# A change to a kernel

A Trainium2 kernel in raw Bass. Each change is traced through the code before it is run; then its result is given, and at the end why.

## The inputs

The reference program's inputs, by name, type and shape:

~~~text
x: float32 [64, 64, 256]
cond_64: float32 [64, 64]
fside_16xSxS_0: float32 [16, 64, 64]
mask_BxS_bf1: bool [64, 64]
mask_BxS_bk0: bool [64, 64]
L0_cond_g_norm: float32 [256]
L0_cond_Wq: float32 [256, 1024]
L0_cond_Wkv: float32 [256, 128]
L0_cond_q_scale: float32 [64]
L0_cond_k_scale: float32 [64]
L0_cond_null_attn_bias: float32 [16]
L0_cond_w0: float32 [1, 256]
L0_cond_b0: float32 [256]
L0_cond_g0: float32 [256]
L0_cond_w1: float32 [256, 256]
L0_cond_b1: float32 [256]
L0_cond_g1: float32 [256]
L0_cond_w2: float32 [256, 16]
L0_cond_b2: float32 [16]
L0_cond_Wout: float32 [1024, 256]
L0_cond_g_out: float32 [256]
L0_ffn_W_fc: float32 [1024, 256]
L0_ffn_W_proj: float32 [256, 1024]
L1_cond_g_in: float32 [256]
L1_cond_null_attn_bias: float32 [16]
L1_cond_Wq: float32 [256, 1024]
L1_cond_Wkv: float32 [256, 128]
L1_cond_Wo: float32 [1024, 256]
L1_cond_g_out: float32 [256]
L1_ffn_g1: float32 [256]
L1_ffn_g2: float32 [256]
L1_ffn_Wq: float32 [256, 256]
L1_ffn_Wkc: float32 [64, 256]
L1_ffn_Wvc: float32 [64, 256]
L1_ffn_Wo: float32 [256, 256]
L1_ffn_Wr: float32 [8, 256]
L1_ffn_expert_bias: float32 [8]
L1_ffn_sW1: float32 [256, 256]
L1_ffn_sW2: float32 [256, 256]
L1_ffn_sW3: float32 [256, 256]
L1_ffn_eW1: float32 [8, 256, 256]
L1_ffn_eW2: float32 [8, 256, 256]
L1_ffn_eW3: float32 [8, 256, 256]
~~~

## The kernel

This version passes the check below. Parts that the changes do not touch are left out, as marked.

~~~python
from contextlib import ExitStack
import concourse.bass as bass
import numpy as np
from concourse import mybir
F32 = mybir.dt.float32
F32R = mybir.dt.float32r
BF16 = mybir.dt.bfloat16
U8 = mybir.dt.uint8
I32 = mybir.dt.int32
ALU = mybir.AluOpType
ACT = mybir.ActivationFunctionType
AX = mybir.AxisListType
P = 128
SEQS, S, D = 64, 64, 256
TILES = SEQS * S // P
KD = D // P
H, DH = 16, 64
INNER = H * DH
CH = INNER // P
KVN = 2 * DH + H
# ... lines 21 to 30 left out
QBANKS = CH // 2
PAIRS = TILES // G2
HB = 4
CB = HB * DH // P
# ... lines 35 to 49 left out
    one, mem, n = np.float32(1.0), np.float32(0.0), 0
# ... lines 51 to 55 left out
def least_with(n):
    low, high = np.float32(0.0).view(np.int32), np.float32(2.0).view(np.int32)
    while high - low > 1:
        mid = (low + high) // 2
        low, high = (low, mid) if spikes(np.int32(mid).view(np.float32)) >= n else (mid, high)
# ... lines 61 to 67 stand in the diff
        eng.wait_ge(sem, n)
def spread(t, par):
    return 32 * (t - par) + 64
def v_there(done, t):
    return 64 * ((done + t) // VV + 1)
def live(t):
    return not isinstance(t, int) or 0 <= t < TILES
# ... lines 75 to 114 left out
def build(nc, a, out):
    ctx = ExitStack()
    with ctx:
        base = -(-nc.sbuf_base // 64) * 64
        place = {}
        def region(name, nbytes, at=None):
# ... lines 121 to 125 left out
        def sb(where, name, shape, dt):
            n = int(np.prod(shape[1:])) * (1 if dt == U8 else 2 if dt == BF16 else 4)
            at, end = place[where]
            place[where][0] = at + -(-n // 32) * 32
            assert place[where][0] <= end, (where, name, place[where][0] - end)
            return nc.alloc_sbuf_tensor_at(name, shape, dt, offset=at)
        K = 1024
# ... lines 133 to 135 left out
        region("const", 12 * K)
        work = region("work", 41 * K)
# ... lines 138 to 141 left out
        region("ffn_work", 41 * K, at=work)
        region("blk_w", 32 * K, at=ffw)
        region("xf_all", 41 * K, at=work)
        assert attw == work + 41 * K
# ... lines 146 to 148 left out
        def sem(name):
            if name not in sems:
                sems[name] = ctx.enter_context(nc.semaphore(name))
            return sems[name]
# ... lines 153 to 157 left out
        psS = ctx.enter_context(nc.psum_tensor("psS", [P, 2, 512], F32))
        psT = ctx.enter_context(nc.psum_tensor("psT", [P, 2, 512], F32))
        psW = ctx.enter_context(nc.psum_tensor("psW", [P, 512], F32))
        psM = ctx.enter_context(nc.psum_tensor("psM", [P, 512], F32))
        ident = sb("const", "ident", [P, P], F32)
        rms_eps = sb("const", "rms_eps", [P, 1], F32)
        ln_eps = sb("const", "ln_eps", [P, 1], F32)
        mhalf = sb("const", "mhalf", [P, 32], F32)
        route_at = place["const"][0]
        mask_w = sb("const", "mask_w", [P, TILES, S // 4], I32)
        negmask = sb("const", "negmask", [P, TILES, S], BF16)
        assert place["const"][0] >= route_at + 6 * K
# ... lines 170 to 175 stand in the diff
        nvcol = sb("const", "nvcol", [P, 1], F32)
        nbias = sb("const", "nbias", [P, H], F32)
        ksc = sb("const", "ksc", [P, 1], F32)
        qsc = sb("const", "qsc", [P, 1], F32)
        ksrow = sb("const", "ksrow", [P, DH], F32)
        qsrow = sb("const", "qsrow", [P, DH], F32)
        tiny = sb("const", "tiny", [P, 8], F32)
        wq = [sb("attw", f"wq{i}", [P, KD, INNER], F32R) for i in range(2)]
        wkvn = [sb("attw", f"wkvn{i}", [P, KD, KVN], F32R) for i in range(2)]
        wout = [sb("attw", f"wout{i}", [P, CH, D], F32R) for i in range(2)]
        st6 = sb("const", "st6", [P, 6], F32)
        mv = [sb("const", f"mv{i}", [P, 2], F32) for i in range(2)]
        vareps = sb("const", "vareps", [P, 1], F32)
        rstd = [sb("const", f"rstd{i}", [P, 1], F32) for i in range(2)]
        kvs = sb("work", "kvs", [P, 2 * DH], F32)
        junk = sb("work", "junk", [P, DH], F32)
        kss = sb("work", "kss", [P, 1], F32)
        kmx = sb("work", "kmx", [P, 1], F32)
        qss = sb("work", "qss", [P, G2, H], F32)
        qmx = [sb("work", f"qmx{i}", [P, G2, H], F32) for i in range(2)]
# ... lines 196 to 202 stand in the diff
        vv = [sb("work", f"vv{i}", [P, 2, DH], F32) for i in range(VV)]
        kT = sb("work", "kT", [P, P], F32)
        m16 = sb("work", "m16", [P, H], F32)
        ex = [sb("work", f"ex{i}", [P, H, S + 1], F32) for i in range(2)]
        den = sb("work", "den", [P, H], F32)
        rden = sb("work", "rden", [P, H], F32)
        pn = sb("work", "pn", [P, H, S], F32)
        pT = sb("work", "pT", [P, CH, P], F32)
        oT = [sb("work", f"oT{i}", [P, CH, P], F32R) for i in range(2)]
        sqT = [sb("work", f"sqT{i}", [P, 2, QT], F32) for i in range(2)]
# ... lines 213 to 215 left out
        qT = [sb(f"qT{i}", f"qT{i}", [P, CH, QT], F32) for i in range(2)]
        xT = [[sb("xT", f"xT{i}{j}", [P, KD, QT], F32R) for j in range(2)] for i in range(2)]
        SS = 512 - G2 * CH
        wfc = [sb("ffw", f"wfc{i}", [P, KD, FF], F32R) for i in range(2)]
        wpr = [sb("ffw", f"wpr{i}", [P, FC, D], F32R) for i in range(2)]
        gout0 = sb("const", "gout0", [P, KD], F32)
# ... lines 222 to 229 left out
        up_bank = (psW[:], psM[:])
        y_bank = (psQ, psS)
# ... lines 232 to 240 left out
        g2col = sb("const", "g2col", [P, KD], F32)
        ebias = sb("const", "ebias", [P, E], F32)
# ... lines 243 to 277 left out
        logits = sb("const", "logits", [P, TILES, E], F32)
        iota8 = sb("const", "iota8", [P, E], F32)
        before_f = sb("const", "before_f", [P, P], F32)
        before = sb("const", "before", [P, P], BF16)
        ones = sb("const", "ones", [P, P], BF16)
        top_w = [sb("const", f"top_w{i}", [P, TILES], F32) for i in range(TOP_K)]
        slots = sb("const", "slots", [1, ROUTED], I32)
# ... lines 285 to 312 left out
        source = sb("const", "source", [P, ROUTED + 8], I32)
        target = sb("const", "target", [P, ROUTED], I32)
# ... lines 315 to 319 left out
        both = [nc.alloc_sbuf_tensor_at(f"both{i}", [P, G4, TOP_K, D], F32, offset=w_at + 24 * K + 8 * K * i) for i in range(GROUPS)]
# ... lines 321 to 324 left out
        lo_kvn = attw + 4 * KD * (2 * INNER + KVN)
        lo_o = attw + 4 * KD * 2 * (INNER + KVN) + 4 * CH * D
        raw_q = nc.alloc_sbuf_tensor_at("raw_q", [P, KD, INNER], F32, offset=lo_q)
        raw_kvn = nc.alloc_sbuf_tensor_at("raw_kvn", [P, KD, KVN], F32, offset=lo_kvn)
        raw_o = nc.alloc_sbuf_tensor_at("raw_o", [P, CH, D], F32, offset=lo_o)
# ... lines 330 to 337 left out
        r_w2 = sb("relpos", "r_w2", [P, KD, H], F32)
        r_rows = {n: sb("relpos", f"r_{n}", [P, D], F32) for n in ("w0", "b0", "g0", "b1", "g1")}
        r_b2 = sb("relpos", "r_b2", [H, 1], F32)
# ... lines 341 to 346 left out
        r_out = sb("relpos", "r_out", [H, P], F32)
        wn_tmp = sb("relpos", "wn_tmp", [P, H, DH], F32)
        rel_dram = nc.dram_tensor("rel_bias", (H, S, P), F32, kind="Internal").ap()
        x_dram = a["x"].rearrange("(t p) d -> p t d", p=P)
        out_dram = out.rearrange("(t p) d -> p t d", p=P)
        LAYERS = (
# ... lines 353 to 359 stand in the diff
            return n + COUNTS[name] if L["done"] else n
        def x_bank(t):
            return psT[:, t, 0:D] if t < 2 else psM[:, 0:D]
        def swapped(v):
# ... lines 364 to 366 left out
        def _(sp):
            def load_layer(L):
                ld = sem("l_loaded")
                sp.dma_start(gcol[:], a[L["g"]].rearrange("(k p) -> p k", p=P), allow_slow_non_contiguous=True).then_inc(ld, 16)
                sp.dma_start(nkb[:], a["null"][0:1, :].to_broadcast([P, DH])).then_inc(ld, 16)
                sp.dma_start(nvb[:], a["null"][1:2, :].to_broadcast([P, DH])).then_inc(ld, 16)
                for half in range(2):
                    sp.dma_start(nvcol[half * DH:(half + 1) * DH, :], a["null"][1:2, :].rearrange("o d -> d o"),
                                 allow_slow_non_contiguous=True).then_inc(ld, 16)
# ... lines 376 to 383 stand in the diff
            def load_ffn(t):
                if t == 2:
                    sp.dma_start(gout0[:], a["g_out0"].rearrange("(k p) -> p k", p=P), allow_slow_non_contiguous=True).then_inc(sem("f_loaded"), 16)
                    sp.dma_start(raw_pr[:], a["Wproj"].rearrange("(k p) n -> p k n", p=P)).then_inc(sem("f_loaded"), 16)
# ... lines 388 to 390 left out
            def load_block(t):
# ... lines 392 to 394 left out
                ld = sem("d_loaded")
                for col, name in ((g1col, "g1"), (g2col, "g2")):
                    sp.dma_start(col[:], a[name].rearrange("(k p) -> p k", p=P), allow_slow_non_contiguous=True).then_inc(ld, 16)
                sp.dma_start(gout1[:], a["g_out1"].rearrange("(o d) -> o d", o=1).to_broadcast([P, D])).then_inc(ld, 16)
                sp.dma_start(ebias[:], a["ebias"].rearrange("(o e) -> o e", o=1).to_broadcast([P, E])).then_inc(ld, 16)
                sp.dma_start(raw_bqkv[:], a["Wqkv"].rearrange("(k p) n -> p k n", p=P)).then_inc(ld, 16)
                sp.dma_start(raw_bwo[:], a["Wo"].rearrange("(k p) n -> p k n", p=P)).then_inc(ld, 16)
                sp.dma_start(bwr[:], a["Wr"].rearrange("(k p) n -> p k n", p=P)).then_inc(ld, 16)
# ... lines 403 to 414 left out
            for half in range(2):
                for row, name in ((ksc, "k_scale"), (qsc, "q_scale")):
                    sp.dma_start(row[half * DH:(half + 1) * DH, :], a[name].rearrange("(d o) -> d o", o=1),
                                 allow_slow_non_contiguous=True).then_inc(sem("l_loaded"), 16)
            for row, name in ((ksrow, "k_scale"), (qsrow, "q_scale")):
                sp.dma_start(row[:], a[name].rearrange("(o d) -> o d", o=1).to_broadcast([P, DH])).then_inc(sem("l_loaded"), 16)
            for name, key in (("w0", "rw0"), ("b0", "rb0"), ("g0", "rg0"), ("b1", "rb1"), ("g1", "rg1")):
                sp.dma_start(r_rows[name][:], a[key].rearrange("(o d) -> o d", o=1).to_broadcast([P, D])).then_inc(sem("rel_loaded"), 16)
# ... lines 423 to 427 left out
            sp.dma_start(rel_dram, r_out[:].unsqueeze(1).to_broadcast([H, S, P])).then_inc(sem("rel_stored"), 16)
            sp.wait_ge(sem("rel_stored"), 16)
            sp.dma_start(bias_t[0:S, :, :], bass.AP(rel_dram.tensor, S - 1, [[P - 1, S], [S * P, H], [1, S]])).then_inc(sem("l_braw"), 16)
            for half in range(2):
                sp.dma_start(swapped(bias_t)[:, :, half, :],
                             bass.AP(rel_dram.tensor, (1 - half) * S * P + S - 1, [[P - 1, S], [2 * S * P, CH], [1, S]])).then_inc(sem("l_braw"), 16)
            spread_v(LAYERS[0], load_ffn)
            sp.wait_ge(sem("const_pool"), CONSTANTS)
# ... lines 436 to 442 stand in the diff
                             a["fside"].rearrange("(c a) i j -> a i c j", a=2)[1 - half]).then_inc(sem("l_braw"), 16)
            spread_v(LAYERS[1], load_block)
            def load_expert(p, slot, done):
                w13 = raw_w[:, slot, 1, 0:2 * KD * D].rearrange("p (k w n) -> p k w n", k=KD, w=2)
# ... lines 447 to 491 left out
        def _(pool):
# ... lines 493 to 496 left out
            nc.gpsimd.memset(rms_eps[:], 1e-6).then_inc(c, 1)
            nc.gpsimd.iota(r_pos[:], pattern=[[0, 1]], base=S - 1, channel_multiplier=-1,
                           allow_small_or_imprecise_dtypes=True).then_inc(c, 1)
            nc.gpsimd.memset(before_f[:], 1.0).then_inc(c, 1)
# ... lines 501 to 510 stand in the diff
                                    pattern=[[-1, P]], channel_multiplier=1).then_inc(c, 1)
            def norm_root(done, t):
                if live(t):
                    pool.wait_ge(sem("t_mv"), done + t + 1)
# ... lines 515 to 528 left out
            def causal(L):
                pool.wait_ge(sem("l_braw"), nth(L, "braw", 48))
                pool.wait_ge(sem("t_rstd"), L["done"] + 4 + 1)
                if L["cosine"]:
                    pool.wait_ge(sem("t_rk"), 1)
                else:
                    pool.wait_ge(sem("f_lo"), FC * GROUPS)
                for half in range(2):
                    v = bias_t[half * S:(half + 1) * S, :, :]
                    nc.gpsimd.affine_select(out=v, in_=v, compare_op=ALU.is_ge, fill=NEG, base=0,
                                            pattern=[[0, H], [-1, S]], channel_multiplier=1).then_inc(sem("l_causal"), 1)
                pool.wait_ge(sem("l_causal"), nth(L, "causal", 2))
            rel_rstd(0)
            def attention(L, between):
                done = L["done"]
                def step(i):
                    t = i - 3
                    if live(t):
                        pool.wait_ge(sem("t_rden"), done + t + 1)
                        reach(pool, sem("t_pTp"), done + t)
# ... lines 549 to 557 stand in the diff
                                                ALU.add).then_inc(sem("t_bm"), 1)
                    t = i
                    if live(t) and L["cosine"]:
                        pool.wait_ge(sem("t_kmx"), t + 1)
# ... lines 562 to 565 left out
                    if live(t) and L["cosine"]:
                        g = t // G2
                        pool.wait_ge(sem("t_qmx"), g + 1)
                        reach(pool, sem("t_snr"), t - 1)
                        nc.gpsimd.tensor_tensor(rq[t % 2][:], qmx[g % 2][:, t % G2, :], mhalf[:, 0:H], ALU.pow).then_inc(sem("t_rq"), 1)
# ... lines 571 to 579 left out
            def ffn_norm(g):
                pool.wait_ge(sem("f_mv"), G4 * g + G4)
                nc.gpsimd.tensor_tensor(fve[:], fmv[:, :, 1], ln_eps[:].to_broadcast([P, G4]), ALU.add).then_inc(sem("f_ve"), 1)
# ... lines 583 to 609 left out
            def block_step(i, par):
                other = (par + 1) % 2
                t = i - 4
                if live(t):
                    pool.wait_ge(sem("t_rden"), BLK + t + 1)
                    reach(pool, sem("t_pTp"), BLK + t)
                    nc.gpsimd.tensor_tensor(bpn[:], be[:], brd[:].unsqueeze(2).to_broadcast([P, HB, S]), ALU.mult).then_inc(sem("t_pn"), 1)
# ... lines 617 to 661 left out
            nc.gpsimd.tensor_tensor(hot_number[:], hot_tile[:], number[:].unsqueeze(2).to_broadcast([P, TOP_K * TILES, ROUTED]),
# ... lines 663 to 678 left out
        def _(act):
            def split_hi(L):
                n = L["n"]
                act.wait_ge(sem("l_loaded"), nth(L, "loaded", LOADED[n]))
                act.wait_ge(sem("l_wn"), nth(L, "wn", KD))
                for k in range(KD):
                    nc.scalar.activation(wkvn[0][:, k, :], raw_kvn[:, k, :], ACT.Copy, scale=gcol[:, k:k + 1]).then_inc(sem("l_whi"), 1)
            def split_q_hi(k):
                nc.scalar.activation(wq[0][:, k, :], raw_q[:, k, :], ACT.Copy, scale=gcol[:, k:k + 1]).then_inc(sem("l_whi"), 1)
            def split_out_hi():
                nc.scalar.activation(wout[0][:], raw_o[:], ACT.Copy).then_inc(sem("l_whi"), 1)
# ... lines 690 to 692 left out
            def rel_transposed(k):
                act.wait_ge(sem("rel_Tp"), k + 1)
                nc.scalar.activation(r_hT[:], psW[:, 0:D], ACT.Copy).then_inc(sem("rel_T"), 1)
            def attention(L, between):
                done = L["done"]
                first_bank = QBANKS * PAIRS * (done // TILES)
                def query_bank(i, cc):
# ... lines 700 to 705 left out
                    ins = nc.scalar.activation(qT[g % 2][:, 2 * n:2 * n + 2, :].rearrange("p c q -> p (c q)"), psQ[:, cc, :], ACT.Copy)
                    if L["cosine"]:
# ... lines 708 to 710 left out
                def step(i):
                    t = i - 1
                    if live(t):
                        act.wait_ge(sem("t_kTp"), done + t + 1)
                        reach(act, sem("t_sp"), done + t)
                        nc.scalar.activation(kT[:], psM[:, 0:P], ACT.Copy, scale=ksc[:, 0:1]).then_inc(sem("t_kT"), 1)
                        if L["cosine"] and t % G2 == 0:
                            act.wait_ge(sem("t_ssm"), i + 1)
                            reach(act, sem("t_qmx"), t // G2)
                            for half, bank in enumerate((psM, psW)):
                                ins = nc.scalar.activation(qss[:].rearrange("p j (c a) -> p j c a", a=2)[:, :, :, half],
                                                           bank[:, SS:512].rearrange("p (j c) -> p j c", c=CH), ACT.Copy)
                            ins.then_inc(sem("t_ssev"), 1)
                    t = i - LATE
                    if live(t):
                        act.wait_ge(sem("t_pTp"), done + t + 1)
                        reach(act, sem("t_pv"), done + t)
                        nc.scalar.activation(pT[:], psT[:].rearrange("p a (c q) -> p (a c) q", q=P), ACT.Copy).then_inc(sem("t_pT"), 1)
# ... lines 729 to 738 stand in the diff
                            nc.scalar.activation(kn[:], psM[:, 0:DH].unsqueeze(1).to_broadcast([P, 2, DH]), ACT.Copy).then_inc(sem("t_kn"), 1)
                        reach(act, sem("t_vp"), done + t)
                        nc.scalar.activation(kvs[:], psM[:, 0:2 * DH], ACT.Copy).then_inc(sem("t_kvs"), 1)
                        if L["cosine"]:
# ... lines 743 to 747 left out
                    if live(t):
                        reach(act, sem("t_wo"), done + t)
                        act.wait_ge(sem("t_pv"), done + t + 1)
                        for b in range(2):
                            nc.scalar.activation(oT[0][:, :, b * S:b * S + S], psS[:, b, :].rearrange("p (c q) -> p c q", q=S),
# ... lines 753 to 760 left out
                    if live(t) and L["cosine"]:
                        act.wait_ge(sem("t_rk"), t + 1)
                        reach(act, sem("t_kTp"), t)
                        nc.scalar.activation(kn[:], kvs[:, 0:DH].unsqueeze(1).to_broadcast([P, 2, DH]), ACT.Copy,
                                             scale=rk[:, 0:1]).then_inc(sem("t_kn"), 1)
                    t = i - LATE
                    if live(t):
                        act.wait_ge(sem("t_wo"), done + t + 1)
                        nc.scalar.activation(O[:, t, :], psW[:, 0:D], ACT.Copy).then_inc(sem("t_oev"), 1)
# ... lines 770 to 773 left out
            def norm_hi(done, t):
                if live(t):
                    g, j = t // G2, t % G2
                    act.wait_ge(sem("t_xTp"), done + t + 1)
                    nc.scalar.activation(xT[g % 2][0][:, :, j * P:j * P + P], x_bank(t).rearrange("p (k q) -> p k q", q=P),
                                         ACT.Copy).then_inc(sem("t_xhi"), 1)
# ... lines 780 to 786 left out
            def second_layer(i):
                if i == -4:
                    rel_silu(1)
                elif i == -3:
                    rel_transposed(1)
                    act.wait_ge(sem("rel_mm"), 2)
                    nc.scalar.activation(r_out[:], psW[0:H, 0:P], ACT.Identity, bias=r_b2[:, 0:1]).then_inc(sem("rel_out"), 1)
                    split_out_hi()
                elif i == TILES - 2:
                    act.wait_ge(sem("f_loaded"), 32)
                    nc.scalar.activation(wpr[0][:], raw_pr[:], ACT.Copy).then_inc(sem("f_whi"), 1)
                elif i == TILES:
                    act.wait_ge(sem("f_loaded"), 48)
                    for k in range(KD):
                        nc.scalar.activation(wfc[0][:, k, :], raw_fc[:, k, :], ACT.Copy, scale=gout0[:, k:k + 1]).then_inc(sem("f_whi"), 1)
# ... lines 802 to 804 left out
            def ffn_in_hi(g, par):
                act.wait_ge(sem("f_cTp"), g + 1)
                reach(act, sem("f_up"), FC * (g - 1))
                nc.scalar.activation(cT[par][0][:], psT[:], ACT.Copy).then_inc(sem("f_chi"), 1)
# ... lines 809 to 812 left out
            def ffn_hi(s, par):
# ... lines 814 to 817 left out
                nc.scalar.activation(hT[par][0][:], hf[par][:], ACT.Copy).then_inc(sem("f_hi"), 1)
            def ffn_out(g, par):
                act.wait_ge(sem("f_dn"), FC * g + FC)
                nc.scalar.activation(cur[:].rearrange("p (a n) -> p a n", a=2), y_bank[par][:], ACT.Copy).then_inc(sem("f_y"), 1)
# ... lines 822 to 844 left out
            def block_weights(i):
                if i == TILES:
                    act.wait_ge(sem("d_loaded"), 16 * 7)
                    for k in range(KD):
                        nc.scalar.activation(bqkv[0][:, k, :], raw_bqkv[:, k, :], ACT.Copy, scale=g1col[:, k:k + 1]).then_inc(sem("d_whi"), 1)
                    nc.scalar.activation(bwo[0][:], raw_bwo[:], ACT.Copy).then_inc(sem("d_whi"), 1)
            attention(LAYERS[1], block_weights)
            act.wait_ge(sem("t_oev"), 2 * TILES)
            def block_step(i, par):
                t = i + 2
                if live(t):
# ... lines 856 to 858 left out
                    nc.scalar.activation(sqj[0][:], O[:, t, :], ACT.Square, scale=float(D) ** -0.5, accum_out=ss1[par][:]).then_inc(sem("d_ss1"), 1)
                t = i - 5
                if live(t):
                    act.wait_ge(sem("t_pv"), BLK + t + 1)
                    reach(act, sem("t_wo"), BLK + t)
                    nc.scalar.activation(boT[0][:], psM[:, 0:D].rearrange("p (k q) -> p k q", q=P), ACT.Copy).then_inc(sem("t_ohi"), 1)
                t = i - 4
                if live(t):
                    act.wait_ge(sem("t_pTp"), BLK + t + 1)
                    reach(act, sem("t_pv"), BLK + t)
                    nc.scalar.activation(bpT[:], psT[:, 1, 0:D].rearrange("p (k q) -> p k q", q=P), ACT.Copy).then_inc(sem("t_pT"), 1)
                t = i - 9
                if live(t):
                    act.wait_ge(sem("d_xfTp"), t + 1)
                    reach(act, sem("d_lgp"), t)
                    nc.scalar.activation(xff[:], psQ[:, 0, D:2 * D].rearrange("p (k q) -> p k q", q=P), ACT.Copy).then_inc(sem("d_xff"), 1)
                t = i - 9
                if live(t):
                    nc.scalar.activation(xf_all[:, t, :], xf[:], ACT.Copy).then_inc(sem("d_xfa"), 1)
# ... lines 878 to 882 left out
                if live(t):
                    act.wait_ge(sem("t_qTp"), t + 1)
                    reach(act, sem("t_sp"), BLK + t)
                    nc.scalar.activation(bqT[:], psT[:, 0, 0:D].rearrange("p (k q) -> p k q", q=P), ACT.Copy).then_inc(sem("t_qT"), 1)
                    nc.scalar.activation(bkT[:], psT[:, 0, D:D + P], ACT.Copy, scale=float(DH) ** -0.5).then_inc(sem("t_kT"), 1)
                t = i - 1
                if live(t):
                    act.wait_ge(sem("t_qp"), 2 * BLK + t + 1)
                    reach(act, sem("t_qTp"), t)
                    nc.scalar.activation(bq[:], psQ[:, 1, 0:D], ACT.Copy).then_inc(sem("t_qn"), 1)
                    nc.scalar.activation(bk[:], psQ[:, 1, D:D + DH].unsqueeze(1).to_broadcast([P, 2, DH]), ACT.Copy).then_inc(sem("t_kn"), 1)
                    nc.scalar.activation(v_all[:, t, :], psQ[:, 1, D + DH:QKV], ACT.Copy).then_inc(sem("t_vp"), 1)
                t = i
                if live(t):
                    act.wait_ge(sem("t_xTp"), BLK + t + 1)
                    reach(act, sem("t_qp"), 2 * BLK + t)
                    nc.scalar.activation(nxT[0][:], psQ[:, 0, 0:D].rearrange("p (k q) -> p k q", q=P), ACT.Copy).then_inc(sem("t_xhi"), 1)
                t = i - 6
                if live(t):
# ... lines 902 to 904 left out
                    nc.scalar.activation(sqj[1][:], O[:, t, :], ACT.Square, scale=float(D) ** -0.5, accum_out=ss2[par][:]).then_inc(sem("d_ss2"), 1)
            pipeline(act, block_step, 4, 10)
            def split_expert(n, part):
# ... lines 908 to 915 left out
                nc.scalar.activation(W[:, slot, 0, third], raw_w[:, slot, 1, third], ACT.Copy,
                                     scale=g2col[:, part:part + 1] if part < KD else 1.0).then_inc(sem("e_whi"), 1)
            def expert_step(i, m, shared=None):
# ... lines 919 to 925 left out
                if kind(t, shared):
                    act.wait_ge(sem("e_xTp"), t + 1)
                    reach(act, sem("e_up"), t - 1)
                    nc.scalar.activation(exT[par][0][:], psM[:, 0:D].rearrange("p (k q) -> p k q", q=P), ACT.Copy).then_inc(sem("e_xhi"), 1)
                t = i - 4
                if kind(t, shared) == "routed":
                    act.wait_ge(sem("e_dn"), t + 1)
                    reach(act, sem(f"e_stored{m}"), stored(t - FIRST, m))
                    nc.scalar.activation(result[m][:], psW[:, 0:D], ACT.Copy).then_inc(sem("e_out"), 1)
                t = i - 3
                if kind(t, shared):
                    act.wait_ge(sem("e_hTp"), t + 1)
                    reach(act, sem("e_dn"), t)
                    nc.scalar.activation(ehT[0][:], psT[:, 0, 0:D].rearrange("p (k q) -> p k q", q=P), ACT.Copy).then_inc(sem("e_hhi"), 1)
# ... lines 940 to 947 left out
            def first_half(i):
                if i in (1, 2):
                    act.wait_ge(sem("r_hot"), 1)
                    k = slice((i - 1) * TILES, i * TILES)
                    nc.scalar.activation(hot_part[:, k, :], hot_tile[:, k, :], ACT.Copy, scale=iota_part[:, 0:1]).then_inc(sem("r_hots"), 1)
# ... lines 953 to 968 left out
        def _(dve):
            def null_key(L):
                n = L["n"]
                dve.wait_ge(sem("l_loaded"), nth(L, "loaded", LOADED[n]))
                nk = sem("l_nk")
                if L["cosine"]:
# ... lines 975 to 991 left out
                for k in range(KD):
# ... lines 993 to 995 left out
                    nc.vector.tensor_tensor(prod, raw_q[:, k, :].rearrange("p (h d) -> p h d", h=H),
                                            nkb[:].unsqueeze(1).to_broadcast([P, H, DH]), ALU.mult).then_inc(nk, 1)
                    dve.wait_ge(nk, nth(L, "nk", (7 if L["cosine"] else 2) + k))
                    nc.vector.tensor_reduce(raw_kvn[:, k, 2 * DH:KVN], prod, AX.X, ALU.add).then_inc(sem("l_wn"), 1)
# ... lines 1000 to 1013 left out
            def masks(L):
                nc.vector.tensor_scalar(negmask[:], mask_w[:].bitcast(U8), -1.0, -NEG, ALU.add, ALU.mult).then_inc(sem("l_mask"), 1)
# ... lines 1016 to 1024 left out
            def attention(L, start, between):
                done = L["done"]
                def step(i):
# ... lines 1028 to 1033 left out
                    if live(t):
                        dve.wait_ge(sem("t_sp"), done + t + 1)
                        reach(dve, sem("t_pn"), done + t - 1)
                        e = ex[t % 2]
                        by_slot = lambda v: v.rearrange("p (c a) j -> p c a j", a=2)
                        scores = psS[:].rearrange("p a (c j) -> p c a j", j=S)
# ... lines 1040 to 1056 stand in the diff
                        dve.wait_ge(sem("t_null"), done + t + 1)
                        nc.vector.tensor_reduce(m16[:], e[:], AX.X, ALU.max).then_inc(sem("t_m0"), 1)
                        dve.wait_ge(sem("t_m0"), done + t + 1)
                        nc.vector.tensor_tensor(e[:], e[:], m16[:].unsqueeze(2).to_broadcast([P, H, S + 1]),
                                                ALU.subtract).then_inc(sem("t_sub"), 1)
                    t = i
                    if live(t):
                        if L["cosine"]:
# ... lines 1065 to 1072 left out
                    if live(t) and L["cosine"] and t % G2 == 0:
# ... lines 1074 to 1083 left out
                    if live(t):
                        for b in range(2):
                            dve.wait_ge(sem("t_ohi"), 2 * (done + t) + b + 1)
                            nc.vector.scalar_tensor_tensor(oT[1][:, :, b * S:b * S + S], psS[:, b, :].rearrange("p (c q) -> p c q", q=S),
# ... lines 1088 to 1101 left out
            dve.wait_ge(sem("const_pool"), CONSTANTS)
# ... lines 1103 to 1147 left out
            def second_layer(i):
                if i == -4:
                    dve.wait_ge(sem("rel_mm"), 1)
                    nc.vector.tensor_tensor(r_h[:], psS[:, 0, 0:D], r_rows["b1"][:], ALU.add).then_inc(sem("rel_chain"), 2)
# ... lines 1152 to 1262 left out
            def block_step(i, par):
# ... lines 1264 to 1292 left out
                if live(t):
                    dve.wait_ge(sem("t_sp"), BLK + t + 1)
                    scores = psS[:, :, 0:CB * S].rearrange("p a (c j) -> p c a j", j=S)
                    nc.vector.tensor_reduce(bm[:].rearrange("p (c a) -> p c a", a=2), scores, AX.X, ALU.max).then_inc(sem("t_m0"), 1)
# ... lines 1297 to 1341 left out
            def route():
# ... lines 1343 to 1346 left out
                dve.wait_ge(sem("const_pool"), CONSTANTS + 6)
# ... lines 1348 to 1405 left out
                nc.vector.tensor_tensor(hot_tile[:], iota_tile[:].unsqueeze(1).to_broadcast([P, TOP_K * TILES, ROUTED]),
                                        pos_tile[:].unsqueeze(2).to_broadcast([P, TOP_K * TILES, ROUTED]), ALU.is_equal).then_inc(sem("r_hot"), 1)
                then(nc.vector.scalar_tensor_tensor(pos_row[:], pos_tile[:], -float(P), places, ALU.mult, ALU.add))
                return ends
            def one_hot_rows(c):
                n = TOP_K * TILES // 4
                q = slice(c * n, c * n + n)
                nc.vector.tensor_tensor(hot_row[:, q, :], iota_row[:].unsqueeze(1).to_broadcast([P, n, P]),
                                        pos_row[:, q].unsqueeze(2).to_broadcast([P, n, P]), ALU.is_equal).then_inc(sem("r_hots"), 1)
# ... lines 1415 to 1496 left out
        def _(pe):
            def attention(L, between):
# ... lines 1499 to 1516 left out
                def query_squares(i):
# ... lines 1518 to 1522 left out
                    for cc in range(2):
                        for h in range(2):
                            for j in range(G2):
                                for half in range(2):
                                    for b in range(2):
                                        at = SS + j * CH + 2 * (n + cc) + h
                                        f = slice(half * DH, half * DH + DH)
                                        mm = nc.tensor.matmul((psM, psW)[half][b * S:b * S + S, at:at + 1],
                                                              sqT[cc][f, h, j * P + b * S:j * P + b * S + S], ind[f, half:half + 1],
                                                              start=True, stop=True, skip_group_check=True)
                    mm.then_inc(sem("t_ssm"), 1)
                def step(i):
                    reach(pe, sem("t_xlo"), done + min(i + 3, TILES))
                    reach(pe, sem("t_kvs"), done + min(i, TILES))
                    if L["cosine"]:
                        query_squares(i)
                    t = i - 1
                    if live(t):
                        pe.wait_ge(sem("t_kn"), done + t + 1)
                        nc.tensor.transpose(psM[:, 0:P], kn[:].rearrange("p a d -> p (a d)"), ident[:]).then_inc(sem("t_kTp"), 1)
                    t = i - LATE
                    if live(t):
                        pe.wait_ge(sem("t_pn"), done + t + 1)
                        reach(pe, sem("t_pT"), done + t)
                        for c in range(CH):
# ... lines 1548 to 1551 left out
                    if live(t):
                        g, at = t // G2, slice(t % G2 * P, t % G2 * P + P)
                        reach(pe, sem("t_kT"), done + t)
                        if L["cosine"]:
                            reach(pe, sem("t_ssev"), (i + 1) // G2)
                        for k in range(KD):
                            for j, (u, w) in enumerate(PASSES):
                                mm = nc.tensor.matmul(psM[:, 0:KVN], xT[g % 2][u][:, k, at], wkvn[w][:, k, :],
# ... lines 1560 to 1563 left out
                    if live(t):
                        pe.wait_ge(sem("t_pT"), done + t + 1)
                        pe.wait_ge(sem(f"t_vv{t % VV}"), v_there(done, t))
                        reach(pe, sem("t_left"), done + min(i - 1, TILES))
                        for b in range(2):
                            for half in range(2):
                                f = slice(half * S, half * S + S)
                                slot = slice((half ^ b) * S, (half ^ b) * S + S)
                                mm = nc.tensor.matmul(psS[f, b, :], vv[t % VV][slot, b, :], pT[slot, :, b * S:b * S + S],
                                                      start=True, stop=True, skip_group_check=True)
# ... lines 1574 to 1579 left out
                    if live(t):
# ... lines 1581 to 1584 left out
                        for u in range(2):
                            if u:
                                pe.wait_ge(sem("t_olo"), 2 * (done + t) + 2)
                            for c in range(CH):
                                for w in range(2 - u):
                                    mm = nc.tensor.matmul(psW[:, 0:D], oT[u][:, c, :], wout[w][:, c, :],
                                                          start=(u == 0 and c == 0 and w == 0), stop=(u == 1 and c == CH - 1))
                        mm.then_inc(sem("t_wo"), 1)
                    t = i - 1
                    if live(t):
                        g, at = t // G2, t % G2 * P
                        reach(pe, sem("t_olo"), 2 * (done + i - LATE + 1) if i >= LATE else 0)
# ... lines 1597 to 1609 stand in the diff
                    if between:
                        between(i)
            pe.wait_ge(sem("const_pool"), CONSTANTS)
            def rel_layer(k):
# ... lines 1614 to 1618 left out
                if k == 0:
                    for c in range(KD):
                        mm = nc.tensor.matmul(psS[:, 0, 0:D], r_hT[:, c, :], r_w1[:, c, :], start=(c == 0), stop=(c == KD - 1))
                    mm.then_inc(sem("rel_mm"), 1)
                else:
                    for c in range(KD):
                        mm = nc.tensor.matmul(psW[0:H, 0:P], r_w2[:, c, :], r_hT[:, c, :], start=(c == 0), stop=(c == KD - 1))
# ... lines 1626 to 1654 left out
            def ffn_down(g, par, f):
# ... lines 1656 to 1659 left out
                for t in range(G4):
                    for j, (u, w) in enumerate(PASSES):
                        mm = nc.tensor.matmul(y_bank[par][:, t // 2, t % 2 * D:t % 2 * D + D], hT[f % 2][u][:, t * P:t * P + P], wpr[w][:, f, :],
                                              start=(f == 0 and j == 0 and t % 2 == 0), stop=(f == FC - 1 and j == 2),
                                              skip_group_check=True)
# ... lines 1665 to 1887 left out
~~~

## The check

Each version is built for the chip and then run in the instruction-level simulator with its race detector on. The run must end, and the outputs must be finite and agree with the reference within bounds. A version can fail by a data race, a semaphore race, a deadlock, NaN or inf, wrong values, a read of memory that it has not written, or a refusal by the build. The simulator fills memory that was never written with NaN and refuses most reads of bytes that still belong to an earlier tile. The race detector takes semaphore waits and drains, with what follows from them, as order. Queue order serves between TensorE's matmuls and transposes, except in the row-tile case below; on another engine it does not order a compute instruction's write after an earlier compute instruction's read, whatever the distance. It also counts as data races, when nothing orders them, two engines on one PSUM bank and 32-partition quadrant, reads included; two matmuls from different row tiles of one tiling mode into one bank and quadrant; and two Pool instructions in which different Q7 cores both read or both write the same 16 partitions, the cores being counted from each operand's start partition. A wait on an engine's compute instruction covers its earlier compute instructions. Most reads of SBUF or PSUM bytes last written under another tensor's name are refused, padding included.

## Change 1, to the kernel above

~~~diff
--- before.py
+++ after.py
@@ -61,7 +61,8 @@
     return float(np.int32(high).view(np.float32))
 LEVELS = [least_with(n + 1) for n in range(LIF_STEPS)]
 BLK = 2 * TILES
-CONSTANTS = 13
+CONSTANTS = 18
+SN = 4
 PASSES = ((0, 0), (0, 1), (1, 0))
 def reach(eng, sem, n):
     if not isinstance(n, int) or n > 0:
@@ -170,6 +171,7 @@
         bias_t = sb("bias", "bias_t", [P, H, S], F32)
         masked = sb("work", "masked_bias", [P, H, S], F32)
         ind = sb("const", "ind", [P, 2], F32)
+        pick = sb("const", "pick", [P, 2, S], BF16)
         gcol = sb("const", "gcol", [P, KD], F32)
         nkb = sb("const", "nkb", [P, DH], F32)
         nvb = sb("const", "nvb", [P, DH], F32)
@@ -196,7 +198,7 @@
         rq = [sb("work", f"rq{i}", [P, H], F32) for i in range(2)]
         rk = sb("work", "rk", [P, 1], F32)
         kn = sb("work", "kn", [P, 2, DH], F32)
-        sn = [sb("work", f"sn{i}", [P, H], F32) for i in range(2)]
+        sn = [sb("work", f"sn{i}", [P, H], F32) for i in range(SN)]
         region("more", 2 * K, at=place["stage"][0] + 16 * K)
         vp = [sb("more", f"vp{i}", [P, DH], F32) for i in range(VP)]
         xn = sb("more", "xn", [P, D], F32)
@@ -353,7 +355,7 @@
             dict(n="a", done=0, cosine=True, mask="mask0", g="g_norm", wq="Wq0", wkv="Wkv0", wo="Wout0", nb="nb0"),
             dict(n="c", done=TILES, cosine=False, mask="mask1", g="g_in", wq="Wq1", wkv="Wkv1", wo="Wo1", nb="nb1"),
         )
-        LOADED = {"a": 16 * 18, "c": 16 * 12}
+        LOADED = {"a": 16 * 20, "c": 16 * 12}
         COUNTS = dict(loaded=LOADED["a"], braw=48, causal=2, nk=6 + KD, wn=KD, whi=2 * KD + 1,
                      wlo=2 * KD + 1, mask=1)
         def nth(L, name, n):
@@ -376,8 +378,13 @@
                 for b in range(2):
                     sp.dma_start(nbias[b * S:(b + 1) * S, :], a[L["nb"]][b:b + 1, :].to_broadcast([S, H])).then_inc(ld, 16)
                 for b in range(2):
-                    sp.dma_start(mask_w[b * S:(b + 1) * S, :, :], a[L["mask"]].rearrange("(t b) j -> b t j", b=2)[b:b + 1]
-                                 .to_broadcast([S, TILES, S // 4])).then_inc(ld, 16)
+                    seq = a[L["mask"]].rearrange("(t b) j -> b t j", b=2)[b:b + 1]
+                    if L["cosine"]:
+                        for half in range(2):
+                            row = half * S + b * (S // 2)
+                            sp.dma_start(mask_w[row:row + S // 2, :, :], seq.to_broadcast([S // 2, TILES, S // 4])).then_inc(ld, 16)
+                    else:
+                        sp.dma_start(mask_w[b * S:(b + 1) * S, :, :], seq.to_broadcast([S, TILES, S // 4])).then_inc(ld, 16)
                 sp.dma_start(raw_q[:], a[L["wq"]].rearrange("(k p) n -> p k n", p=P)).then_inc(ld, 16)
                 sp.dma_start(raw_kvn[:, :, 0:2 * DH], a[L["wkv"]].rearrange("(k p) n -> p k n", p=P)).then_inc(ld, 16)
                 sp.dma_start(raw_o[:], a[L["wo"]].rearrange("(k p) n -> p k n", p=P)).then_inc(ld, 16)
@@ -436,7 +443,7 @@
             sp.dma_start(xf_dram[0:1, :], blank[:]).then_inc(sem("xf_stored"), 16)
             sp.wait_ge(sem("t_oev"), TILES)
             load_layer(LAYERS[1])
-            sp.wait_ge(sem("t_bm"), TILES)
+            sp.wait_ge(sem("t_sum"), TILES)
             sp.dma_start(bias_t[0:S, :, :], a["fside"].rearrange("h i j -> i h j")).then_inc(sem("l_braw"), 16)
             for half in range(2):
                 sp.dma_start(swapped(bias_t)[:, :, half, :],
@@ -501,10 +508,15 @@
             nc.gpsimd.memset(ones[:], 1.0).then_inc(c, 1)
             nc.gpsimd.memset(blank[:], 0.0).then_inc(c, 1)
             nc.gpsimd.memset(ind[:], 0.0).then_inc(c, 1)
-            pool.wait_ge(c, 9)
+            nc.gpsimd.memset(pick[:], 0.0).then_inc(c, 1)
+            pool.wait_ge(c, 10)
             for half in range(2):
                 nc.gpsimd.memset(ind[half * DH:(half + 1) * DH, half:half + 1], 1.0).then_inc(c, 1)
-                pool.wait_ge(c, 10 + half)
+                pool.wait_ge(c, 11 + 3 * half)
+                for b in range(2):
+                    row = half * S + b * (S // 2)
+                    nc.gpsimd.memset(pick[row:row + 1, b, :], 1.0).then_inc(c, 1)
+                    pool.wait_ge(c, 12 + 3 * half + b)
             nc.gpsimd.affine_select(out=before_f[:], in_=before_f[:], compare_op=ALU.is_gt, fill=0.0, base=0,
                                     pattern=[[1, P]], channel_multiplier=-1).then_inc(c, 1)
             nc.gpsimd.affine_select(out=ident[:], in_=ident[:], compare_op=ALU.not_equal, fill=1.0, base=0,
@@ -549,9 +561,10 @@
                         nc.gpsimd.tensor_tensor(pn[:], ex[t % 2][:, :, 0:S], rden[:].unsqueeze(2).to_broadcast([P, H, S]),
                                                 ALU.mult).then_inc(sem("t_pn"), 1)
                     t = i - 1
-                    if live(t):
+                    if t == 0:
+                        causal(L)
+                    if live(t) and not L["cosine"]:
                         if t == 0:
-                            causal(L)
                             pool.wait_ge(sem("l_mask"), nth(L, "mask", 1))
                         reach(pool, sem("t_sum"), done + t)
                         nc.gpsimd.tensor_tensor(masked[:], bias_t[:], negmask[:, t:t + 1, :].to_broadcast([P, H, S]),
@@ -729,10 +742,10 @@
                     t = i
                     if live(t):
                         act.wait_ge(sem("t_kvp"), done + t + 1)
-                        reach(act, sem("t_null"), done + t - 1)
-                        nc.scalar.activation(sn[t % 2][0:S, :], psM[0:S, 2 * DH:KVN], ACT.Copy)
+                        reach(act, sem("t_null"), done + t - SN + 1)
+                        nc.scalar.activation(sn[t % SN][0:S, :], psM[0:S, 2 * DH:KVN], ACT.Copy)
                         for half in range(2):
-                            nc.scalar.activation(sn[t % 2][S:P, :].rearrange("p (c a) -> p c a", a=2)[:, :, half],
+                            nc.scalar.activation(sn[t % SN][S:P, :].rearrange("p (c a) -> p c a", a=2)[:, :, half],
                                                  psM[S:P, 2 * DH:KVN].rearrange("p (c a) -> p c a", a=2)[:, :, 1 - half], ACT.Copy)
                         if not L["cosine"]:
                             reach(act, sem("t_kTp"), done + t)
@@ -1040,17 +1053,18 @@
                         if L["cosine"]:
                             dve.wait_ge(sem("t_rq"), t + 1)
                             scale = rq[t % 2][:].rearrange("p (c a) -> p c a", a=2).unsqueeze(3).to_broadcast([P, CH, 2, S])
-                            nc.vector.tensor_tensor(by_slot(e[:, :, 0:S]), scores, scale, ALU.mult).then_inc(sem("t_left"), 1)
-                            nc.vector.tensor_tensor(e[:, :, S], sn[t % 2][:], rq[t % 2][:], ALU.mult).then_inc(sem("t_snr"), 1)
-                            dve.wait_ge(sem("t_bm"), t + 1)
-                            dve.wait_ge(sem("t_left"), t + 1)
-                            nc.vector.tensor_tensor(e[:, :, 0:S], e[:, :, 0:S], masked[:], ALU.add).then_inc(sem("t_sum"), 1)
+                            nc.vector.tensor_tensor(e[:, :, S], sn[t % SN][:], rq[t % 2][:], ALU.mult).then_inc(sem("t_snr"), 1)
                             dve.wait_ge(sem("t_snr"), t + 1)
                             nc.vector.tensor_tensor(e[:, :, S], e[:, :, S], nbias[:], ALU.add).then_inc(sem("t_null"), 1)
+                            nc.vector.tensor_tensor(by_slot(e[:, :, 0:S]), scores, scale, ALU.mult).then_inc(sem("t_left"), 1)
+                            if t == 0:
+                                dve.wait_ge(sem("l_causal"), 2)
+                            dve.wait_ge(sem("t_left"), t + 1)
+                            nc.vector.tensor_tensor(e[:, :, 0:S], e[:, :, 0:S], bias_t[:], ALU.add).then_inc(sem("t_sum"), 1)
                         else:
-                            dve.wait_ge(sem("t_bm"), done + t + 1)
+                            dve.wait_ge(sem("t_bm"), t + 1)
                             nc.vector.tensor_tensor(by_slot(e[:, :, 0:S]), scores, by_slot(masked[:]), ALU.add).then_inc(sem("t_left"), 1)
-                            nc.vector.tensor_tensor(e[:, :, S], sn[t % 2][:], nbias[:], ALU.add).then_inc(sem("t_null"), 1)
+                            nc.vector.tensor_tensor(e[:, :, S], sn[t % SN][:], nbias[:], ALU.add).then_inc(sem("t_null"), 1)
                             dve.wait_ge(sem("t_left"), done + t + 1)
                             dve.sem_inc(sem("t_sum"), 1)
                         dve.wait_ge(sem("t_sum"), done + t + 1)
@@ -1597,13 +1611,23 @@
                         reach(pe, sem("t_left"), done + t)
                         pe.wait_ge(sem("t_kT"), done + t + 1)
                         apart(pe, (sem("t_qev"), first_bank + QBANKS * (g + 1)))
+                        if L["cosine"]:
+                            if t == 0:
+                                pe.wait_ge(sem("l_mask"), 1)
+                            for a in range(2):
+                                for b in range(2):
+                                    q = slice(b * S, b * S + S)
+                                    f = slice((a ^ b) * S, (a ^ b) * S + S)
+                                    nc.tensor.matmul(psS[q, a, :].rearrange("p (c j) -> p c j", j=S), pick[f, b, :],
+                                                     negmask[f, t:t + 1, :].to_broadcast([S, CH, S]),
+                                                     start=True, stop=False, skip_group_check=True)
                         for c in range(CH):
                             for half in range(2):
                                 for b in range(2):
                                     f = slice(half * DH, half * DH + DH)
                                     q = slice(b * S, b * S + S)
                                     mm = nc.tensor.matmul(psS[q, half ^ b, c * S:c * S + S], qT[g % 2][f, c, at + b * S:at + b * S + S],
-                                                          kT[f, q], start=True, stop=True, skip_group_check=True)
+                                                          kT[f, q], start=not L["cosine"], stop=True, skip_group_check=True)
                         mm.then_inc(sem("t_sp"), 1)
                 for i in range(-1, TILES + LATE):
                     step(i)
~~~

### Trace

1. Hunks in order.
- `CONSTANTS` 13 to 18, `SN = 4`.
- New `pick` [P,2,64] BF16 in "const".
- `sn` grows from 2 to 4 slots in "work".
- `LOADED["a"]` 18 to 20 DMAs; layer a's mask goes into `mask_w` as four 32-row DMAs.
- SP's `bias_t` reload waits on `t_sum` instead of `t_bm`.
- Pool builds `pick` and renumbers its `const_pool` waits.
- Pool forms `masked` only in layer c; `causal` runs in both layers.
- ACT writes `sn[t % SN]` behind `t_null` at `done + t - SN + 1`.
- DVE, layer a: null column first, then the `rq` scale, then `+ bias_t`; layer c waits `t_bm` at t+1.
- PE, layer a: four mask matmuls into `psS`, then score matmuls with `start=False`.

2. Constant counts. Nine increments preceded the old wait, and `pick`'s memset makes ten. Half 0: `ind` 11, `pick` rows 0 and 32 give 12 and 13. Half 1: 14, then rows 64 and 96 give 15 and 16. The waits are 11,12,13 and 14,15,16. Two `affine_select` calls reach 18. Each small memset starts at another partition, so Q7 core 0 writes rows another core cleared; `pool.wait_ge(c, 10)` and the following waits separate them. PE waits `CONSTANTS` before any read of `pick`.

3. Space. `sn` adds 128 bytes. The printed "work" tensors, taking G2=2, come to 35,744 bytes plus 512 per `vv` slot, against 41,984. `pick` adds 256 bytes to "const" (12,288). Printed const tensors reach about 11,008 before `slots`. The value of `ROUTED` is left out, so that total cannot be formed; this stays a small risk. `pick` sits after `negmask`, which ends exactly at `route_at + 6 * K`, so the routing overlay does not obviously cover it.

4. Loads. Common DMAs of `load_layer`: 1+2+2+2+2+3 = 12. Layer a adds four scale columns and two rows, 18, and two more mask DMAs, 20. Layer c still issues 12, and `nth` adds 320 through `COUNTS`. Rows: half 0 gives 0-31 seq 0 and 32-63 seq 1; half 1 gives 64-95 seq 0 and 96-127 seq 1. All 128 rows are written.

5. Does the mask matmul give the right mask? For (a,b), contraction rows f = (a^b)*64 onward. `pick[f, b, :]` is one only at row (a^b)*64 + 32b, which holds sequence b. Output `psS[b*S.., a, :]` therefore receives sequence b's mask in all 64 rows, repeated over 8 chunks: 512 fp32 columns, one bank. The other rows contribute zero times a finite value. Both operands are bf16 and written. The values are right.

6. Accumulation bits. The Trainium skill's PSUM page says `first_mm` clears the bank over the quadrants written and that a later matmul without it adds where the bit is set. The four start matmuls cover (bank 0,q 0), (bank 0,q 64), (bank 1,q 0), (bank 1,q 64), which are disjoint. All precede the score matmuls, so every score column finds its bit set and adds once.

7. Row tiles. Could a mask matmul and a score matmul from different row tiles meet in one bank and quadrant? Scores use half = bank^b, and the mask uses f = a^b: (0,0) row 0, (0,1) row 64, (1,0) row 64, (1,1) row 0, the same for both. The PV matmuls have output half `half` in bank b and slot `half ^ b`, again the same relation. K=M=64 in each, so queue order serves.

8. WAR on `psS`. The mask matmuls come after `reach(... "t_left", done + t)`, the `t_olo` reach, `t_kT` and `apart`. DVE's scaled copy, the reader of tile t-1's scores, still increments `t_left`. Closed.

9. `l_mask` on PE. DVE had to issue `masks` before its own tile 0 `t_bm` wait, since Pool waited on it. That old wait lay just after the `t_sp` wait with only setup printed in between. PE's new wait before `t_sp` 1 should be met; the exact call site is left out. Layer c's rewrite of `negmask` follows SP's `t_oev` 32, which follows PE's last `t_wo`, after all mask matmuls.

10. The reorder on DVE. `rq[t % 2]` is now read by `t_snr` first and by the `t_left` instruction later, yet Pool's rewrite for tile t only has `reach(pool, sem("t_snr"), t - 1)`, covering the null column of t-2. Can Pool overwrite `rq` while scale t-2 still reads it?

11. Pool also waits `t_qmx` >= g+1. PE's scores of tile i-1 need `t_olo` through tile i-LATE, and DVE's `oT[1]` block follows its score and qmx blocks. Thus DVE cannot be scoring tile i-1 at step i; it fits only i-2. Likewise qmx needs ACT's `t_ssev` of step 2g+1, so it fits step 2g+1, after score tile 2g-1. Assuming the unprinted increment of `t_qmx` is DVE's, its wait covers `t_left` through 2g-1: for t=2g that exceeds t-2, and for t=2g+1 it equals t-2. Pool's `t_rden` wait for tile i-3 covers the same tile if `rq` is formed at i-1. First trip t=2: qmx(1) comes after score 1, covering score 0. Last t=31: qmx(15) covers score 29. The block indices are partly left out, but this closes the question.

12. `sn` slots. For t=4 ACT waits `t_null` 1, tile 0. For t=31 it waits 28, tile 27, same slot 3. Layer c t=0 waits 29, tile 28, slot 0, since 32 is a multiple of 4. In layer a `t_null` follows the `sn` read. DVE's read of `sn` follows `t_sp`, which follows `t_kT`, later on ACT than the `sn` writes.

13. `bias_t`. DVE waits `l_causal` 2 at t=0; Pool's `causal` waits `l_braw` 48 itself. SP reloads after `t_sum` 32, attached to the last DVE read of `bias_t`. Pool's layer c causal needs `l_braw` 96, hence that reload, so neither 32 nor 2 can be met by a later layer's increment.

14. `t_bm` now counts 1 to 32 in layer c only, and DVE waits t+1. Pool's `masked` write waits `t_sum` 32+t, which follows DVE's read of tile t-1. The removed layer a `t_sum` wait on Pool guarded only `masked`, as far as printed; the pn, rk and rq writes keep DVE waits.

15. Arithmetic. The mask is now scaled by `rq` before the bias. A masked score becomes NEG times a positive factor and stays strongly negative for a large NEG; an unmasked one is unchanged. The null column remains unmasked, so each row has a finite maximum. NEG's value is left out.

16. The riskiest new access is the late DVE read of `rq` in the `t_left` instruction, closed by Pool's `t_qmx` wait (and `t_rden`). Residual risks are const space and the unprinted `masks` site. The forecast is a pass.

Verdict before the run: it passes the check (chance of passing: 80 in 100).

### Result

The version passed the check. It also gave the right result on a Trainium2 chip.

## Why change 1 passed

A near version failed with a data race:

~~~text
PsumBankConflict: PSUM bank conflict (core 0): PE WRITE(psS) and the earlier PE WRITE(psS) both use PSUM bank 3, partitions 64-95, and nothing orders them: the earlier instruction is PE instruction #171 and engine PE is only synchronized with PE instructions through #141. PSUM collision: two Tensor Engine matmuls from different row tiles (stationary operands at SBUF partitions 64 and 0, tiling mode 64x64) write the same PSUM bank quadrant (partitions 64-127 and 64-127) without ordering. The PE array runs different row tiles of one tiling mode concurrently; on trn2 this is NRT error 1004 (PSUM_COLLISION) at 4 or more fp32 columns per matmul and silently wrong sums at 1-2 columns.
[cut]
~~~

From that version to this one (the hunks that bear on the fault; 2 others are left out):

~~~diff
--- before.py
+++ after.py
@@ -172,5 +172,5 @@
         masked = sb("work", "masked_bias", [P, H, S], F32)
         ind = sb("const", "ind", [P, 2], F32)
-        pick = sb("const", "pick", [P, S], BF16)
+        pick = sb("const", "pick", [P, 2, S], BF16)
         gcol = sb("const", "gcol", [P, KD], F32)
         nkb = sb("const", "nkb", [P, DH], F32)
@@ -379,6 +379,11 @@
                     sp.dma_start(nbias[b * S:(b + 1) * S, :], a[L["nb"]][b:b + 1, :].to_broadcast([S, H])).then_inc(ld, 16)
                 for b in range(2):
-                    sp.dma_start(mask_w[b * S:(b + 1) * S, :, :], a[L["mask"]].rearrange("(t b) j -> b t j", b=2)[b:b + 1]
-                                 .to_broadcast([S, TILES, S // 4])).then_inc(ld, 16)
+                    seq = a[L["mask"]].rearrange("(t b) j -> b t j", b=2)[b:b + 1]
+                    if L["cosine"]:
+                        for half in range(2):
+                            row = half * S + b * (S // 2)
+                            sp.dma_start(mask_w[row:row + S // 2, :, :], seq.to_broadcast([S // 2, TILES, S // 4])).then_inc(ld, 16)
+                    else:
+                        sp.dma_start(mask_w[b * S:(b + 1) * S, :, :], seq.to_broadcast([S, TILES, S // 4])).then_inc(ld, 16)
                 sp.dma_start(raw_q[:], a[L["wq"]].rearrange("(k p) n -> p k n", p=P)).then_inc(ld, 16)
                 sp.dma_start(raw_kvn[:, :, 0:2 * DH], a[L["wkv"]].rearrange("(k p) n -> p k n", p=P)).then_inc(ld, 16)
@@ -508,7 +513,9 @@
             for half in range(2):
                 nc.gpsimd.memset(ind[half * DH:(half + 1) * DH, half:half + 1], 1.0).then_inc(c, 1)
-                pool.wait_ge(c, 11 + 2 * half)
-                nc.gpsimd.memset(pick[half * S:half * S + 1, :], 1.0).then_inc(c, 1)
-                pool.wait_ge(c, 12 + 2 * half)
+                pool.wait_ge(c, 11 + 3 * half)
+                for b in range(2):
+                    row = half * S + b * (S // 2)
+                    nc.gpsimd.memset(pick[row:row + 1, b, :], 1.0).then_inc(c, 1)
+                    pool.wait_ge(c, 12 + 3 * half + b)
             nc.gpsimd.affine_select(out=before_f[:], in_=before_f[:], compare_op=ALU.is_gt, fill=0.0, base=0,
                                     pattern=[[1, P]], channel_multiplier=-1).then_inc(c, 1)
@@ -1611,6 +1618,7 @@
                                 for b in range(2):
                                     q = slice(b * S, b * S + S)
-                                    nc.tensor.matmul(psS[q, a, :].rearrange("p (c j) -> p c j", j=S), pick[q, :],
-                                                     negmask[q, t:t + 1, :].to_broadcast([S, CH, S]),
+                                    f = slice((a ^ b) * S, (a ^ b) * S + S)
+                                    nc.tensor.matmul(psS[q, a, :].rearrange("p (c j) -> p c j", j=S), pick[f, b, :],
+                                                     negmask[f, t:t + 1, :].to_broadcast([S, CH, S]),
                                                      start=True, stop=False, skip_group_check=True)
                         for c in range(CH):
~~~

The place where this could most easily have broken is the mask matmul. It opens each `psS` region with `start=True`, and score matmuls then add to the same bank and quadrants with no wait between.

The deciding rule is stated in the message and agrees with the Trainium skill's PSUM page: TensorE writes from different row tiles of one tiling mode may not share a bank and quadrant unordered, and among writes of one tiling mode there queue order serves only within one row tile.

Scores for bank `half ^ b` read `qT[g % 2][f, ...]` from `half * DH`, so bank a of sequence b uses row a^b times 64. `f = slice((a ^ b) * S, (a ^ b) * S + S)` gives the mask the same rows: 0, 64, 64, 0 for (0,0), (0,1), (1,0), (1,1).

The near version read `pick[q, :]` and `negmask[q, ...]`, hence row 64b. At a=1, b=1 that is row 64, while the score with half 0, b=1 starts at row 0 and writes the same bank and partitions 64-127. This matches the message's "64 and 0"; bank 3 is likely `psS[:, 1, :]`. By the code, (1,0) differs as well.

Reading sequence b from either half needs both sequences in each half. The 32-row mask loads supply them, and `pick[row:row + 1, b, :]` selects row (a^b)*64 + 32b.

The trace in hindsight. The forecast was right. Step 7 decided it: its four row tiles agree with the score and PV loops, and the near run shows the failure when they do not.

Step 2 is false in "Each small memset starts at another partition": the `pick` memset at row 0 starts at partition 0, where the clearing memset also starts.

Step 9 is false in "with only setup printed in between": before the old `t_bm` wait stood a `t_rq` wait and the `t_left` and `t_snr` instructions.

Step 11 rested on left-out block indices and a guessed `t_qmx` increment. Steps 3, 9 and 15 also leaned on left-out lines. The pass settles those doubts about space, the `masks` site and the `rq` overwrite as far as the check goes.

To carry over. When a matmul is added that starts an accumulation which existing matmuls finish, compare the start partition of its contraction operands with theirs for every bank and quadrant. If moving the rows is needed to match, check that the data and the selector really exist in those rows.
